# A change to a kernel

A Trainium2 kernel in raw Bass. Each change is traced through the code before it is run; then its result is given, and at the end why.

## The inputs

From the reference program:

~~~python
kernel_name = 'mk_decoder_postln_d1_seqx_r4_260e45'
~~~

The reference program's inputs, by name, type and shape:

~~~text
x: float32 [4, 512, 512]
ctx_1024: float32 [4, 512, 256]
L0_attn_w_qkv: float32 [512, 1536]
L0_attn_w_o: float32 [512, 512]
L0_xattn_Wq: float32 [128, 256]
L0_xattn_bq: float32 [128]
L0_xattn_Wk: float32 [128, 256]
L0_xattn_bk: float32 [128]
L0_ffn_w_gate: float32 [2048, 512]
L0_ffn_w_up: float32 [2048, 512]
L0_ffn_w_down: float32 [512, 2048]
~~~

## The kernel

This version passes the check below. Parts that the changes do not touch are left out, as marked.

~~~python
from contextlib import ExitStack
import numpy as np
import concourse.bass as bass
from concourse import mybir
F32 = mybir.dt.float32
F32R = mybir.dt.float32r
BF16 = mybir.dt.bfloat16
ALU = mybir.AluOpType
ACT = mybir.ActivationFunctionType
AX_X = mybir.AxisListType.X
P = 128
B, T, D = 4, 512, 512
C = 256
H, DH = 16, 32
HG = P // DH
NG = H // HG
TT = T // P
KD = D // P
KC = C // P
FF = 2048
# ... lines 21 to 27 left out
SCALE = 1.0 / float(np.sqrt(np.float32(DH)))
FWHT_SCALE = float(np.float32(1.0 / np.sqrt(FF)))
NTILES = B * T // P
CONST = {"ident": (0, 128), "mask_s": (128, 384), "mask_st": (384, 640), "h128": (640, 768), "h16": (768, 896)}
NCONST = 896
# ... lines 33 to 51 left out
        self.place = {n: i + 1 for i, n in enumerate(self.names)}
        assert len(self.place) == len(self.names)
        self.n = len(self.names)
    def after(self, name, turn=0, primed=0):
        return turn * self.n + (self.place[name] + primed)
def wait_apart(eng, semaphore, value, passed):
    eng.wait_ge(semaphore, value)
    eng.sem_inc(passed, 1)
def prepare_weights(nc, io, const, w, scratch):
    with ExitStack() as ctx:
        def sb(name, shape, dt):
            return ctx.enter_context(nc.sbuf_tensor(name, shape, dt))
        def sem(name):
            return ctx.enter_context(nc.semaphore(name))
# ... lines 66 to 86 left out
        hi_ready = sem("w_hi_ready")
# ... lines 88 to 92 left out
        def _(sp):
# ... lines 94 to 105 left out
            sp.dma_start(raw[0][:, :].rearrange("p (r h) -> p r h", h=D),
                         io["up"].rearrange("(r p) h -> p r h", p=P)).then_inc(weight_loaded[2], 16)
            sp.wait_ge(lo_ready, 1)
            sp.dma_start(raw[1][:, :].rearrange("p (r i) -> p r i", i=FF),
                         io["down"].rearrange("(r p) i -> p r i", p=P)).then_inc(weight_loaded[3], 16)
            for k, (name, _, _) in enumerate(ffn):
                sp.wait_ge(turned_copied, NB * (k + 1))
                sp.dma_start(scratch[name], turned[k % 2][:]).then_inc(turned_stored[k], 16)
            for k in range(len(ffn)):
                sp.wait_ge(turned_stored[k], 16)
        @block.scalar
        def _(act):
# ... lines 118 to 121 left out
            act.copy(w["o_hi"][:].rearrange("p c n -> p (c n)"), raw[1][:, KD * 3 * D:]).then_inc(hi_ready, 1)
            act.wait_ge(xw_turned, 1)
            act.copy(w["x_hi"][:], xw_ps[:, :]).then_inc(hi_ready, 1)
            for k in range(len(ffn)):
                if k >= 2:
                    act.wait_ge(turned_stored[k - 2], 16)
                for n in range(NB):
# ... lines 129 to 131 left out
                    act.copy(turned[k % 2][:, n * 1024:(n + 1) * 1024], turn_ps[n % 4][:, :]).then_inc(turned_copied, 1)
        @block.vector
        def _(dve):
            links = [0]
            def link(ins):
                links[0] += 1
                ins.then_inc(chain, 1)
                dve.wait_ge(chain, links[0])
# ... lines 140 to 142 left out
            for name, dst in (("ident", "ident_b"), ("mask_s", "mask_s"), ("mask_st", "mask_st")):
                a, b = CONST[name]
                dve.tensor_copy(const[dst][:], const["f32"][:, a:b]).then_inc(consts_ready, 1)
# ... lines 146 to 150 left out
            def make_ternary(k, buf):
                link(dve.tensor_scalar(raw[buf][:], raw[buf][:], w["scale"][:, k:k + 1], ROUND, ALU.mult, ALU.add))
                if k:
                    dve.wait_ge(turned_full, NB * k)
                if k == 2:
                    for r in range(KD):
                        cols = slice(r * FF, (r + 1) * FF)
# ... lines 158 to 166 left out
            dve.wait_ge(hi_ready, 1)
            dve.tensor_tensor(w["qkv_lo"][:].rearrange("p c n -> p (c n)"), raw[1][:, 0:KD * 3 * D],
                              w["qkv_hi"][:].rearrange("p c n -> p (c n)"), ALU.subtract)
            dve.tensor_tensor(w["o_lo"][:].rearrange("p c n -> p (c n)"), raw[1][:, KD * 3 * D:],
                              w["o_hi"][:].rearrange("p c n -> p (c n)"), ALU.subtract).then_inc(lo_ready, 1)
            dve.wait_ge(hi_ready, 2)
# ... lines 173 to 182 left out
        def _(pe):
            a, b = CONST["ident"]
            ident = const["f32"][:, a:b]
            pe.wait_ge(small_loaded, 80)
            for i in range(2):
                for c in range(KC):
                    ins = pe.transpose(xw_ps[:, (i * KC + c) * P:(i * KC + c + 1) * P],
                                       xw_raw[:, i, c * P:(c + 1) * P], ident)
            ins.then_inc(xw_turned, 1)
            pe.wait_ge(consts_ready, 4)
            for k, (name, _, _) in enumerate(ffn):
# ... lines 194 to 196 left out
                for n in range(NB):
                    m = NB * k + n
                    if m >= 4:
                        pe.wait_ge(turned_copied, m - 3)
                    for j in range(8):
                        if name == "down":
                            jb, r = 2 * n + j // 4, j % 4
                            src = ternary[:, r * FF + jb * P:r * FF + (jb + 1) * P]
                        else:
                            c, r = n // 2, 8 * (n % 2) + j
                            src = ternary[:, r * D + c * P:r * D + (c + 1) * P]
                        ins = pe.transpose(turn_ps[n % 4][:, j * P:(j + 1) * P], src, const["ident_b"][:])
                    ins.then_inc(turned_full, 1)
# ... lines 210 to 291 stand in the diff
    energies = Order(n for n, _ in items if n[0] == "energy")
    tiles = Order(range(TT))
    with ExitStack() as ctx:
        def sb(name, shape, dt):
            return ctx.enter_context(nc.sbuf_tensor(name, shape, dt))
        def sem(name):
            return ctx.enter_context(nc.semaphore(name))
        x_sb = sb("x_sb", [P, TT, D], F32)
        ctx_sb = sb("ctx_sb", [P, TT, C], F32)
# ... lines 301 to 314 stand in the diff
        x_inv = sb("x_inv", [P, TT], F32)
        stats = sb("stats", [P, TT, 6], F32)
        moments = sb("moments", [P, TT, 2], F32)
        rstd = sb("rstd", [P, TT], F32)
        power = sb("power", [P, 1], F32)
# ... lines 320 to 326 stand in the diff
        hi_ready = sem("hi_ready")
# ... lines 328 to 334 stand in the diff
        x_norm_ready = sem("x_norm_ready")
        o_ready = sem("o_ready")
        o_lo_ready = sem("o_lo_ready")
        var_ready = sem("var_ready")
        power_ready = sem("power_ready")
        eps_added = sem("eps_added")
# ... lines 341 to 352 stand in the diff
            eng.wait_ge(full[k], banks[k].after(name, b))
        def wait_emptied(eng, b, *names):
            for name in names:
                k = bank_of[name]
                eng.wait_ge(emptied[k], banks[k].after(name, b, primed=1))
        @block.sync
# ... lines 359 to 394 stand in the diff
            pool.memset(power[:], -0.5).then_inc(power_ready, 1)
            pool.wait_ge(power_ready, 2)
            with pool.Fori(0, B) as b:
                for n in range(2 * TT):
                    t = n % TT
                    pool.wait_ge(var_ready, b * (2 * TT) + (n + 1))
                    pool.tensor_tensor(rstd[:, t:t + 1], moments[:, t, 1:2], eps[:], ALU.add).then_inc(eps_added, 1)
                    pool.wait_ge(eps_added, b * (2 * TT) + (n + 1))
                    pool.tensor_tensor(rstd[:, t:t + 1], rstd[:, t:t + 1], power[:], ALU.pow).then_inc(rstd_ready, 1)
        @block.scalar
        def _(act):
            with act.Fori(0, B) as b:
# ... lines 407 to 413 stand in the diff
                    if kind == "xproj":
                        i = name[1]
# ... lines 416 to 433 stand in the diff
                        t = name[1]
                        wait_full(act, b, name)
                        act.copy(v_sb[:, t, :], src[:, :]).then_inc(emptied[bank], 1)
                    if kind == "energy":
                        t = name[1]
                        act.wait_ge(x_max_ready, energies.after(name, b))
                        act.activation(e_sb[:, t // 2, t % 2, :], src[:, :], ACT.Exp, bias=x_neg_max[:, t:t + 1],
# ... lines 441 to 462 stand in the diff
                    links[0] += 1
                    ins.then_inc(chain, 1)
                    dve.wait_ge(chain, b * CHAIN + links[0])
# ... lines 466 to 480 stand in the diff
                    done = None
                    if kind == "ctxT":
                        c = name[1]
                        done = lower((ctxT[1][:, c, :], ctxT[0][:, c, :]), src[:, :], name)
                    if kind == "xproj":
                        i = name[1]
                        dve.wait_ge(hi_ready, halves.after(name, b))
                        done = dve.scalar_tensor_tensor(out=xqk[i][1], in0=src[:, :], scalar=w["bias"][:, i:i + 1],
                                                        in1=xqk[i][0], op0=ALU.add, op1=ALU.subtract)
# ... lines 490 to 500 stand in the diff
                    if kind == "x1T":
                        t = name[1]
                        done = lower((xT[1][:, :, t * P:(t + 1) * P], xT[0][:, :, t * P:(t + 1) * P]),
                                     src[:, :].rearrange("p (c l) -> p c l", c=KD), name)
                    if done is not None:
                        done.then_inc(emptied[bank], 1)
                    if kind == "energy":
# ... lines 508 to 514 stand in the diff
                    if kind == "ms":
                        g, j, a = name[1:]
                        wait_full(dve, b, name)
                        if a == 0:
                            out, value = neg_max[:, 0:2, j], src[:, :].rearrange("p (t k) -> p t k", t=2)
                        else:
                            out, value = neg_max[:, a + 1, j:j + 1], src[:, 0:(384, 512)[a - 1]]
# ... lines 522 to 551 stand in the diff
                    pe.matmul(out, lhs[1], rhs[0], start=False, stop=False)
# ... lines 553 to 562 stand in the diff
                        c = name[1]
                        if c == 0:
                            pe.wait_ge(ctx_loaded, b * 16 + 16)
                        for t in range(TT):
                            ins = pe.transpose(out[:, t * P:(t + 1) * P], ctx_sb[:, t, c * P:(c + 1) * P], ident)
                    if kind == "xproj":
                        i = name[1]
                        wait_emptied(pe, b, ("ctxT", KC - 2), ("ctxT", KC - 1))
                        for c in range(KC):
                            cols = slice((i * KC + c) * P, (i * KC + c + 1) * P)
                            ins = three_terms(out[:, :], [w["x_hi"][:, cols], w["x_lo"][:, cols]],
                                              [ctxT[0][:, c, :], ctxT[1][:, c, :]], c == 0, c == KC - 1)
                    if kind == "energy":
                        t = name[1]
                        wait_emptied(pe, b, ("xproj", 0), ("xproj", 1))
                        ins = three_terms(out[:, :], [h[:, t * P:(t + 1) * P] for h in xqk[0]], xqk[1])
                    if kind == "aT":
                        n = name[1]
                        pe.wait_ge(x_norm_ready, energies.after(("energy", TT - 1), b))
                        for t in range(TT):
                            ins = pe.transpose(out[:, t * P:(t + 1) * P], e_sb[:, t // 2, t % 2, n * P:(n + 1) * P], ident)
# ... lines 584 to 599 stand in the diff
                        for c in range(KD):
                            ins = three_terms(out[:, :], [h[:, c, t * P:(t + 1) * P] for h in xT],
                                              [w["qkv_hi"][:, c, 2 * D:], w["qkv_lo"][:, c, 2 * D:]], c == 0, c == KD - 1)
                    if kind == "ms":
                        g, j, a = name[1:]
                        if a == 0 and j == 0:
                            pe.wait_ge(stacks_loaded[g % 2], b * (2 * N_STACK) + (g // 2 + 1) * N_STACK)
                        q, k = stack[0:96, g % 2, 0, j, :], stack[0:96, g % 2, 1, j, :]
                        for t in ((0, 1), (2,), (3,))[a]:
                            n = max(256, (t + 1) * P)
                            at = 256 * t if a == 0 else 0
                            pe.matmul(out[:, at:at + n], q[:, t * P:(t + 1) * P], k[:, 0:n], start=True, stop=False)
                            lo, m = (0, 256) if t == 0 else (at + t * P, P)
                            ins = pe.matmul(out[:, lo:lo + m], ident_b, const["mask_s"][:, 0:m], start=False, stop=True)
                    if kind == "mt":
# ... lines 615 to 625 stand in the diff
                            at = 256 if kt == 3 else 0
                            pe.matmul(out[:, at:at + n], k[:, kt * P:(kt + 1) * P], q[:, T - n:T], start=True, stop=False)
# ... lines 628 to 664 stand in the diff
                        for c in range(KD):
                            ins = pe.transpose(out[:, c * P:(c + 1) * P], x_sb[:, t, c * P:(c + 1) * P], ident)
                    if kind == "xm":
                        t = name[1]
                        wait_emptied(pe, b, ("x1T", t))
# ... lines 670 to 676 stand in the diff
        def sb(name, shape, dt):
            return ctx.enter_context(nc.sbuf_tensor(name, shape, dt))
        def sem(name):
            return ctx.enter_context(nc.semaphore(name))
        gate_w = sb("gate_w", [P, KD, FF], BF16)
        up_w = sb("up_w", [P, KD, FF], BF16)
        down_w = sb("down_w", [P, FT, D], BF16)
        x2 = sb("x2", [P, NTILES, D], F32)
        x2q_f = sb("x2q_f", [P, D], F32)
        x2q = sb("x2q", [P, D], BF16)
        x2qT = sb("x2qT", [P, KD, P], BF16)
# ... lines 688 to 699 left out
        out_sb = sb("ff_out", [P, 2, D], F32)
        stats = sb("ff_stats", [P, 6], F32)
        moments = sb("ff_moments", [P, 2], F32)
        rstd = sb("ff_rstd", [P, 1], F32)
# ... lines 704 to 731 left out
        rstd_ready = sem("ff_rstd_ready")
# ... lines 733 to 735 left out
        passed = sem("ff_waits_passed")
# ... lines 737 to 739 left out
        N_QX = 7
# ... lines 741 to 753 left out
        def after(per, tile, n=0):
            return tile * per + (n + 1)
        block = ctx.enter_context(nc.Block())
        @block.sync
        def _(sp):
            sp.dma_start(x2[:, 0:1, :], scratch["x2"][0:1].rearrange("n p d -> p n d")).then_inc(x2_loaded[0], 16)
            sp.dma_start(gate_w[:].rearrange("p c n -> p (c n)"), scratch["gate"]).then_inc(ffn_loaded[0], 16)
            sp.dma_start(up_w[:].rearrange("p c n -> p (c n)"), scratch["up"]).then_inc(ffn_loaded[0], 16)
            sp.dma_start(x2[:, 1:, :], scratch["x2"][1:].rearrange("n p d -> p n d")).then_inc(x2_loaded[1], 16)
            sp.dma_start(down_w[:].rearrange("p c n -> p (c n)"), scratch["down"]).then_inc(ffn_loaded[1], 16)
            with sp.Fori(0, NTILES // 2) as pair:
                i = pair * 2
                for t in range(2):
                    wait_apart(sp, out_ready, i + (t + 1), passed)
                    sp.dma_start(out_rows[bass.ds(i + t, 1), :, :].rearrange("o p d -> (o p) d"),
                                 out_sb[:, t, :]).then_inc(out_stored[t], 16)
            for t in range(2):
                sp.wait_ge(out_stored[t], 16 + 16 * NTILES // 2)
        @block.gpsimd
        def _(pool):
# ... lines 774 to 776 left out
            with pool.Fori(0, NTILES) as i:
                pool.wait_ge(var_ready, i + 1)
                pool.tensor_tensor(rstd[:], moments[:, 1:2], eps[:], ALU.add).then_inc(eps_added, 1)
# ... lines 780 to 782 left out
        def _(act):
# ... lines 784 to 795 left out
            def body(i, k, has_next, has_0, has_1, has_2, has_3):
# ... lines 797 to 802 left out
                def silu(n):
                    act.wait_ge(gu_full, after(NS, i, n))
                    act.wait_ge(inner_ready, i * NS + (n + 1))
                    act.activation(gated[:, n % 2, :], gu_ps[n % 2][:, 0, :], ACT.Silu,
                                   scale=row[:, k, 3:4]).then_inc(gate_read, 1)
# ... lines 808 to 847 left out
        def _(dve):
# ... lines 849 to 851 left out
            def quantise_x2(i, k, first):
                c = lambda n: row[:, k, n:n + 1]
                x = x2[:, bass.ds(i, 1), :].rearrange("p o d -> p (o d)")
                at = i * N_QX
                step = [0]
                def link(ins):
                    step[0] += 1
                    ins.then_inc(x_chain, 1)
                    dve.wait_ge(x_chain, at + step[0])
# ... lines 861 to 872 left out
            def body(i, k, has_next, has_0, has_1, has_2, has_3):
# ... lines 874 to 890 left out
                step = [0]
                def link(ins):
                    step[0] += 1
                    ins.then_inc(y_chain, 1)
                    dve.wait_ge(y_chain, (i - 2) * N_QY + step[0])
# ... lines 896 to 959 left out
        def _(pe):
            a, b = CONST["ident"]
            ident = const["f32"][:, a:b]
# ... lines 963 to 974 left out
            def body(i, k, has_next, has_0, has_1, has_2, has_3):
# ... lines 976 to 1023 left out
                def turn_y2q(tile, n):
# ... lines 1025 to 1029 left out
                    for j in range(8):
                        cols = slice((8 * n + j) * P, (8 * n + j + 1) * P)
# ... lines 1032 to 1089 left out
def decoder_layer(nc, io):
    with ExitStack() as ctx:
        def sb(name, shape, dt):
            return ctx.enter_context(nc.sbuf_tensor(name, shape, dt))
        const = {"f32": sb("const_f32", [P, NCONST], F32), "ident_b": sb("ident_b", [P, P], BF16),
                 "mask_s": sb("mask_s", [P, 256], BF16), "mask_st": sb("mask_st", [P, 256], BF16),
                 "ones32": sb("ones32", [P, DH], F32)}
        w = {"inv": sb("w_inv", [P, 4], F32), "scale": sb("w_scale", [P, 4], F32), "bias": sb("bias", [P, 2], F32)}
        scratch = {"gate": nc.dram_tensor("gate_ternary", (P, KD * FF), BF16).ap(),
                   "up": nc.dram_tensor("up_ternary", (P, KD * FF), BF16).ap(),
                   "down": nc.dram_tensor("down_ternary", (P, FT * D), BF16).ap(),
                   "x2": nc.dram_tensor("x2_rows", (NTILES, P, D), F32).ap()}
        with ExitStack() as inner:
            for name, shape in (("qkv", [P, KD, 3 * D]), ("o", [P, KD, D]), ("x", [P, 2 * C])):
                for half in ("hi", "lo"):
                    w[f"{name}_{half}"] = inner.enter_context(nc.sbuf_tensor(f"w_{name}_{half}", shape, F32R))
# ... lines 1106 to 1111 left out
def kernel(**inputs):
# ... lines 1113 to 1117 left out
    arrays, io = {}, {}
    for name, short in zip(_INS, _SHORT):
        a = _np.ascontiguousarray(inputs[name])
        arrays[f"in_{name}"] = a
        io[short] = nc.dram_tensor(f"in_{name}", a.shape, _mybir.dt.from_np(a.dtype), kind="ExternalInput").ap()
    arrays["in_constants"] = constants()
    io["consts"] = nc.dram_tensor("in_constants", (P, NCONST), F32, kind="ExternalInput").ap()
    io["out"] = nc.dram_tensor("out_0", (B, T, D), F32, kind="ExternalOutput").ap()
# ... lines 1126 to 1128 left out
~~~

## The check

Each version is built for the chip and then run in the instruction-level simulator with its race detector on. The run must end, and the outputs must be finite and agree with the reference within bounds. A version can fail by a data race, a semaphore race, a deadlock, NaN or inf, wrong values, a read of memory that it has not written, or a refusal by the build. The simulator fills memory that was never written with NaN and refuses most reads of bytes that still belong to an earlier tile. The race detector takes semaphore waits and drains, with what follows from them, as order. Queue order serves between TensorE's matmuls and transposes, except in the row-tile case below; on another engine it does not order a compute instruction's write after an earlier compute instruction's read, whatever the distance. It also counts as data races, when nothing orders them, two engines on one PSUM bank and 32-partition quadrant, reads included; two matmuls from different row tiles of one tiling mode into one bank and quadrant; and two Pool instructions in which different Q7 cores both read or both write the same 16 partitions, the cores being counted from each operand's start partition. A wait on an engine's compute instruction covers its earlier compute instructions. Most reads of SBUF or PSUM bytes last written under another tensor's name are refused, padding included.

## Change 1, to the kernel above

~~~diff
--- before.py
+++ after.py
@@ -210,82 +210,95 @@
 W0, W1, M0, M1, S0, S1, OB, DB = range(8)
 def attention_items():
     work = []
-    flip = [0]
-    def item(*name, bank=None):
-        if bank is None:
-            bank = (W0, W1)[flip[0] % 2]
-            flip[0] += 1
-        work.append((name, bank))
-    mflip = [0]
-    def max_scores(g, j):
-        for a in range(3):
-            item("ms", g, j, a, bank=(M0, M1)[mflip[0] % 2])
-            mflip[0] += 1
-    sflip = [0]
-    def scores(g, j):
-        for a in range(3):
-            item("st", g, j, a, bank=(S0, S1)[sflip[0] % 2])
-            sflip[0] += 1
+    turns = {}
+    def bank_in(ring):
+        turns[ring] = turns.get(ring, -1) + 1
+        return ring[turns[ring] % len(ring)]
+    start, wide, m_ring, s_ring = (W0, W1, M0, M1, S0, S1), (W0, W1), (M0, M1), (S0, S1)
+    def item(*name, ring=start, bank=None, parts=1):
+        bank = bank_in(ring) if bank is None else bank
+        return [(name, bank, k, parts) for k in range(parts)]
+    def step(*name):
+        work.append((name, None, 0, 1))
     for c in range(KC):
-        item("ctxT", c)
-    item("xproj", 0)
-    item("xproj", 1)
-    for c in range(KD):
-        item("xT", c)
-    item("proj", 0, 0)
-    item("proj", 0, 1)
-    item("energy", 0)
-    item("energy", 1)
-    item("v", 0)
-    max_scores(0, 0)
-    item("energy", 2)
-    max_scores(0, 1)
-    item("energy", 3)
-    max_scores(0, 2)
-    item("v", 1)
-    max_scores(0, 3)
-    item("mt", 0)
-    item("proj", 1, 0)
-    item("proj", 1, 1)
+        work.extend(item("ctxT", c))
+    work.extend(item("xT", 0))
+    work.extend(item("xT", 1))
+    work.extend(item("xproj", 0))
+    work.extend(item("xT", 2))
+    work.extend(item("xT", 3))
+    work.extend(item("xproj", 1))
+    for i in range(2):
+        work.extend(item("proj", 0, i))
+        step("proj_out", 0, i)
+    for t in range(TT):
+        work.extend(item("energy", t))
+        work.extend(item("v", t))
+        if t:
+            step("e_norm", t - 1)
+    step("e_norm", TT - 1)
+    filler = []
+    for i in range(2):
+        filler += item("proj", 1, i, ring=wide, parts=3)
+    for k in range(3 * HG):
+        work.extend(item("ms", 0, k // 3, k % 3, ring=m_ring))
+        if k % 2 == 1:
+            work.append(filler.pop(0))
+    work.extend(item("mt", 0, ring=m_ring))
     for n in range(TT):
-        item("aT", n)
-    item("v", 2)
-    item("v", 3)
-    before = None
+        work.extend(item("aT", n, bank=(S0, S1, M1, M0)[n]))
+        if n < 2:
+            step("proj_out", 1, n)
+    wo = [item("wo", t, bank=(W0, W1, M0, M1)[t], parts=NG) for t in range(TT)]
     for g in range(NG):
-        for j in range(HG):
-            scores(g, j)
-            if before:
-                work.append((("av",) + before, None))
-                if before[1] == HG - 1:
-                    work.append((("av_end", before[0]), None))
-            before = (g, j)
-            if g + 1 < NG:
-                if j == 1:
-                    max_scores(g + 1, 0)
-                    max_scores(g + 1, 1)
-                if j == 2:
-                    max_scores(g + 1, 2)
-                    max_scores(g + 1, 3)
-                if j == 3:
-                    item("mt", g + 1)
-            if g + 2 < NG and j == 3:
-                item("proj", g + 2, 0)
-                item("proj", g + 2, 1)
-    work.append((("av",) + before, None))
-    work.append((("av_end", before[0]), None))
+        filler = [[] for _ in range(3 * HG)]
+        if g + 2 < NG:
+            parts = item("proj", g + 2, 0, ring=wide, parts=3) + item("proj", g + 2, 1, ring=wide, parts=3)
+            for k in range(6):
+                filler[k] = [parts[k]]
+        if g == NG - 2:
+            for k, t, part in ((1, 0, 0), (2, 1, 0), (5, 0, 1), (7, 1, 1)):
+                filler[k] = [wo[t][part]]
+        if g == NG - 1:
+            for k, (t, part) in enumerate(((2, 0), (2, 1), (3, 0), (3, 1))):
+                filler[k + 1] = [wo[t][part]]
+            for t in range(TT):
+                filler[t + 7] = [wo[t][2]]
+        for k in range(3 * HG):
+            unit, j = divmod(k, HG)
+            work.extend(item("st", g, j, unit, ring=s_ring))
+            work.extend(filler[k])
+            if k == 3 and g:
+                step("o_out", g - 1)
+            if k >= 6 and g + 1 < NG:
+                for m in (2 * (k - 6), 2 * (k - 6) + 1):
+                    work.extend(item("ms", g + 1, m // 3, m % 3, ring=m_ring))
+            if k in (7, 8) and g + 2 < NG:
+                step("proj_out", g + 2, k - 7)
+            if k in (5, 9):
+                step("av", g, (k - 5) // 4)
+        if g + 1 < NG:
+            work.extend(item("mt", g + 1, ring=m_ring))
+        step("av", g, 2)
+        step("av_end", g)
+    step("o_out", NG - 1)
     for t in range(TT):
-        work.append((("wo_a", t), None))
-    for t in range(TT):
-        item("wo", t, bank=(M0, M1, S0, S1)[t])
-    for t in range(TT):
-        item("x1T", t)
-        item("xm", t)
+        work.append(wo[t][NG - 1])
+    x1T = [item("x1T", t, ring=s_ring)[0] for t in range(TT)]
+    xm = [item("xm", t, bank=(W0, W1, M0, M1)[t])[0] for t in range(TT)]
+    for n in ("add 0", "add 1", "norm 0", "x1T 0", "add 2", "norm 1", "x1T 1", "add 3", "norm 2", "x1T 2", "norm 3", "xm 0", "x1T 3",
+              "xm 1", "xadd 0", "xm 2", "xadd 1", "xnorm 0", "xm 3", "xadd 2", "xnorm 1", "xadd 3", "xnorm 2", "xnorm 3"):
+        kind, t = n.split()
+        if kind in ("x1T", "xm"):
+            work.append({"x1T": x1T, "xm": xm}[kind][int(t)])
+        else:
+            step(kind, int(t))
     return work
 def is_split(name):
-    return name[0] in ("ctxT", "xproj", "xT", "proj", "mt", "aT", "av_end", "x1T")
+    return name[0] in ("ctxT", "xproj", "xT", "proj_out", "mt", "aT", "o_out", "x1T")
 def attention(nc, io, const, w, scratch):
-    items = attention_items()
+    steps = attention_items()
+    items = [(n, b) for n, b, k, parts in steps if k == parts - 1]
     banks = [Order(n for n, b in items if b == k) for k in range(6)]
     bank_of = {n: b for n, b in items if b is not None}
     halves = Order(n for n, _ in items if is_split(n))
@@ -301,14 +314,12 @@
         xT = [sb(f"xT_{h}", [P, KD, T], F32R) for h in ("hi", "lo")]
         stack = sb("stack", [P, 2, 2, HG, T], F32R)
         stage = sb("stage", [P, 2, 2, T], F32R)
-        shift = sb("shift", [HG, 2, T], F32R)
         v_sb = sb("v_sb", [P, TT, D], F32)
-        p_sb = sb("p_sb", [P, 2, 1408], F32)
+        p_sb = sb("p_sb", [P, 2, HG, T], F32)
         oT = sb("oT", [P, 2, NG, T], F32R)
         aT = [sb(f"aT_{h}", [P, TT, T], F32R) for h in ("hi", "lo")]
-        den_inv = sb("den_inv", [P, T], F32)
         o_f32 = sb("o_f32", [P, T], F32)
-        out_sb = sb("out_sb", [P, 2, D], F32)
+        out_sb = sb("out_sb", [P, TT, D], F32)
         neg_max = sb("neg_max", [P, TT, HG], F32)
         x_neg_max = sb("x_neg_max", [P, TT], F32)
         x_sum = sb("x_sum", [P, TT], F32)
@@ -320,7 +331,7 @@
         eps = sb("eps", [P, 1], F32)
         ctxT = [oT[:, h, 0:KC, :] for h in range(2)]
         xqk = [[oT[:, h, 2 + i, :] for h in range(2)] for i in range(2)]
-        e_sb = p_sb[:, :, 0:1024].rearrange("p a (b n) -> p a b n", b=2)
+        e_sb = p_sb[:, :, 0:2, :]
         ps = [ctx.enter_context(nc.psum_tensor(f"bank{k}", [P, 512], F32)) for k in range(8)]
         full = [sem(f"full{k}") for k in range(6)]
         emptied = [sem(f"emptied{k}") for k in range(6)]
@@ -328,7 +339,6 @@
         x_loaded = sem("x_loaded")
         ctx_loaded = sem("ctx_loaded")
         stacks_loaded = [sem(f"stacks_loaded{k}") for k in range(2)]
-        shift_loaded = sem("shift_loaded")
         stack_ones = sem("stack_ones")
         av_done = sem("av_done")
         x_max_ready = sem("x_max_ready")
@@ -341,12 +351,12 @@
         rstd_ready = sem("rstd_ready")
         x1_ready = sem("x1_ready")
         x2_ready = sem("x2_ready")
-        x2_stored = [sem(f"x2_stored{k}") for k in range(2)]
+        x2_stored = [sem(f"x2_stored{k}") for k in range(TT)]
         passed = sem("waits_passed")
         chain = sem("attention_chain")
         CHAIN = TT + NG + 2 * TT
-        N_STACK = 6 * HG * 16
-        N_SHIFT = 2 * HG * 16
+        N_STACK = 3 * HG * 16
+        UNITS = 3 * NG
         block = ctx.enter_context(nc.Block())
         def wait_full(eng, b, name):
             k = bank_of[name]
@@ -359,36 +369,48 @@
         def _(sp):
             def load_stacks(b, g):
                 for i in range(2):
-                    if i == 0 and g >= 2:
-                        k = bank_of[("st", g - 2, HG - 1, 2)]
-                        wait_apart(sp, full[k], banks[k].after(("st", g - 2, HG - 1, 2), b), passed)
-                    wait_emptied(sp, b, ("proj", g, i))
-                    for j in range(HG):
-                        rows = slice(DH * j, DH * (j + 1))
-                        for place, half in enumerate(((0, 0, 1), (0, 1, 0))[i]):
-                            sp.dma_start(stack[DH * place:DH * (place + 1), g % 2, i, j, :].bitcast(F32),
-                                         stage[rows, i, half, :].bitcast(F32)).then_inc(stacks_loaded[g % 2], 16)
-            def load_shift(b, g):
-                wait_emptied(sp, b, ("mt", g))
-                for half in range(2):
-                    for j in range(HG):
-                        sp.dma_start(stack[96 + half:97 + half, g % 2, 0, j, :].bitcast(F32),
-                                     shift[j:j + 1, half, :].bitcast(F32)).then_inc(shift_loaded, 16)
-            with sp.Fori(0, B) as b:
+                    at = bank_of[("proj", g, i)]
+                    wait_apart(sp, emptied[at], banks[at].after(("proj", g, i), b, primed=1), passed)
+                if g >= 2:
+                    last = ("st", g - 2, HG - 1, 2)
+                    wait_apart(sp, full[bank_of[last]], banks[bank_of[last]].after(last, b), passed)
+                halves_of_both = stage[:].rearrange("p i h t -> p (i h) t")
+                for j in range(HG):
+                    for place, pair in enumerate((slice(0, 3, 2), slice(0, 4, 3), slice(1, 3))):
+                        sp.dma_start(stack[DH * place:DH * (place + 1), g % 2, :, j, :].bitcast(F32),
+                                     halves_of_both[DH * j:DH * (j + 1), pair, :].bitcast(F32)).then_inc(stacks_loaded[g % 2], 16)
+            def load_ctx(b):
                 sp.dma_start(ctx_sb[:], io["ctx"][bass.ds(b, 1), :, :].rearrange("o (t p) c -> p (o t) c", p=P)).then_inc(ctx_loaded, 16)
-                sp.dma_start(x_sb[:], io["x"][bass.ds(b, 1), :, :].rearrange("o (t p) d -> p (o t) d", p=P)).then_inc(x_loaded, 16)
+            def load_x(b, t):
+                sp.dma_start(x_sb[:, t, :], io["x"][bass.ds(b, 1), t * P:(t + 1) * P, :].rearrange("o p d -> (o p) d")).then_inc(x_loaded, 16)
+            def body(b, more):
                 for name, _ in items:
-                    if name[0] == "proj" and name[2] == 1:
+                    if name[0] == "proj_out" and name[2] == 1 and name[1] < 2:
                         load_stacks(b, name[1])
-                    if name[0] == "mt":
-                        load_shift(b, name[1])
-                    if name[0] == "xm":
+                    if name[0] == "av_end" and name[1] + 2 < NG:
+                        load_stacks(b, name[1] + 2)
+                    if name == ("av_end", 0) and more:
+                        k = bank_of[("ctxT", KC - 1)]
+                        wait_apart(sp, full[k], banks[k].after(("ctxT", KC - 1), b), passed)
+                        load_ctx(b + 1)
+                    if name[0] == "xnorm":
                         t = name[1]
                         wait_apart(sp, x2_ready, tiles.after(t, b), passed)
                         sp.dma_start(scratch["x2"][bass.ds(b * TT + t, 1), :, :].rearrange("o p d -> (o p) d"),
-                                     out_sb[:, t % 2, :]).then_inc(x2_stored[t % 2], 16)
-            for k in range(2):
-                sp.wait_ge(x2_stored[k], 16 + 16 * B * TT // 2)
+                                     out_sb[:, t, :]).then_inc(x2_stored[t], 16)
+                    if name[0] == "xadd" and more:
+                        t = name[1]
+                        k = bank_of[("xm", t)]
+                        wait_apart(sp, emptied[k], banks[k].after(("xm", t), b, primed=1), passed)
+                        load_x(b + 1, t)
+            load_ctx(0)
+            for t in range(TT):
+                load_x(0, t)
+            with sp.Fori(0, B - 1) as b:
+                body(b, True)
+            body(B - 1, False)
+            for t in range(TT):
+                sp.wait_ge(x2_stored[t], 16 * B)
         @block.gpsimd
         def _(pool):
             pool.memset(eps[:], LN_EPS).then_inc(power_ready, 1)
@@ -407,7 +429,7 @@
                 for name, bank in items:
                     kind = name[0]
                     src = ps[bank] if bank is not None else None
-                    if is_split(name) and kind != "av_end":
+                    if is_split(name) and bank is not None:
                         wait_full(act, b, name)
                     if kind == "ctxT":
                         act.copy(ctxT[0][:, name[1], :], src[:, :]).then_inc(hi_ready, 1)
@@ -416,18 +438,21 @@
                         act.activation(xqk[i][0], src[:, :], ACT.Identity, bias=w["bias"][:, i:i + 1]).then_inc(hi_ready, 1)
                     if kind == "xT":
                         act.copy(xT[0][:, name[1], :], src[:, :]).then_inc(hi_ready, 1)
-                    if kind == "proj":
+                    if kind == "proj_out":
                         g, i = name[1:]
-                        act.copy(stage[:, i, 0, :], src[:, :]).then_inc(hi_ready, 1)
+                        wait_full(act, b, ("proj", g, i))
+                        if g and i == 0:
+                            act.wait_ge(stacks_loaded[(g - 1) % 2], b * (2 * N_STACK) + ((g - 1) // 2 + 1) * N_STACK)
+                        act.copy(stage[:, i, 0, :], ps[bank_of[("proj", g, i)]][:, :]).then_inc(hi_ready, 1)
                     if kind == "mt":
-                        act.copy(shift[:, 0, :], src[0:HG, :]).then_inc(hi_ready, 1)
+                        act.copy(stack[96:96 + HG, name[1] % 2, 0, 0, :], src[96:96 + HG, :]).then_inc(hi_ready, 1)
                     if kind == "aT":
                         act.copy(aT[0][:, name[1], :], src[:, :]).then_inc(hi_ready, 1)
                     if kind == "x1T":
                         t = name[1]
                         act.copy(xT[0][:, :, t * P:(t + 1) * P],
                                  src[:, :].rearrange("p (c l) -> p c l", c=KD)).then_inc(hi_ready, 1)
-                    if kind == "av_end":
+                    if kind == "o_out":
                         act.wait_ge(o_ready, b * NG + (name[1] + 2))
                         act.copy(oT[:, 0, name[1], :], o_f32[:]).then_inc(hi_ready, 1)
                     if kind == "v":
@@ -441,22 +466,22 @@
                                        accum_out=x_sum[:, t:t + 1]).then_inc(emptied[bank], 1)
                     if kind == "st":
                         g, j, a = name[1:]
-                        s = HG * g + j
-                        if a == 0 and s >= 2:
-                            act.wait_ge(av_done, b * H + (s - 1))
+                        u = 3 * g + a
+                        if j == 0 and u >= 2:
+                            act.wait_ge(av_done, b * UNITS + (u - 1))
                         wait_full(act, b, name)
-                        lo, n = ((0, 512), (512, 384), (896, 512))[a]
-                        act.activation(p_sb[:, s % 2, lo:lo + n], src[:, 0:n], ACT.Exp, scale=SCALE).then_inc(emptied[bank], 1)
+                        n = (512, 384, 512)[a]
+                        act.activation(p_sb[:, u % 2, j, 0:n], src[:, 0:n], ACT.Exp, scale=SCALE).then_inc(emptied[bank], 1)
         @block.vector
         def _(dve):
-            dve.memset(stack[96:128, :, :, :, :].bitcast(F32), 0.0).then_inc(stack_ones, 1)
-            dve.wait_ge(stack_ones, 1)
-            dve.memset(stack[96:98, :, 1, :, :].bitcast(F32), 1.0).then_inc(stack_ones, 1)
+            dve.memset(stack[96:128, :, 0, :, :].bitcast(F32), 0.0).then_inc(stack_ones, 1)
+            a, _ = CONST["ident"]
+            for j in range(HG):
+                dve.tensor_copy(stack[96:128, :, 1, j, :],
+                                const["f32"][96:128, a + 96 + j:a + 97 + j].to_broadcast([32, 2, T])).then_inc(stack_ones, 1)
             for k in range(6):
                 dve.sem_inc(emptied[k], 1)
             dve.sem_inc(o_ready, 1)
-            for k in range(2):
-                dve.sem_inc(x2_stored[k], 16)
             with dve.Fori(0, B) as b:
                 links = [0]
                 def link(ins):
@@ -466,15 +491,14 @@
                 def lower(out, src, name):
                     dve.wait_ge(hi_ready, halves.after(name, b))
                     return dve.tensor_tensor(out[0], src, out[1], ALU.subtract)
-                norms = [0]
-                def layer_norm(t, out, value):
+                def row_moments(t, value):
                     links[0] += 1
                     dve.bn_stats(stats[:, t, :], value).then_inc(chain, 1)
                     wait_apart(dve, chain, b * CHAIN + links[0], passed)
                     dve.bn_aggr(moments[:, t, :], stats[:, t, :]).then_inc(var_ready, 1)
-                    norms[0] += 1
-                    dve.wait_ge(rstd_ready, b * (2 * TT) + norms[0])
-                    return dve.tensor_scalar(out, value, moments[:, t, 0:1], rstd[:, t:t + 1], ALU.subtract, ALU.mult)
+                def normalise(n, t, value):
+                    dve.wait_ge(rstd_ready, b * (2 * TT) + (n + 1))
+                    return dve.tensor_scalar(value, value, moments[:, t, 0:1], rstd[:, t:t + 1], ALU.subtract, ALU.mult)
                 for name, bank in items:
                     kind = name[0]
                     src = ps[bank] if bank is not None else None
@@ -490,11 +514,15 @@
                     if kind == "xT":
                         c = name[1]
                         done = lower((xT[1][:, c, :], xT[0][:, c, :]), src[:, :], name)
-                    if kind == "proj":
-                        i = name[2]
-                        done = lower((stage[:, i, 1, :], stage[:, i, 0, :]), src[:, :], name)
+                    if kind == "proj_out":
+                        g, i = name[1:]
+                        at = bank_of[("proj", g, i)]
+                        lower((stage[:, i, 1, :], stage[:, i, 0, :]), ps[at][:, :], name).then_inc(emptied[at], 1)
                     if kind == "mt":
-                        done = lower((shift[:, 1, :], shift[:, 0, :]), src[0:HG, :], name)
+                        dve.wait_ge(hi_ready, halves.after(name, b))
+                        for j in range(1, HG):
+                            done = dve.tensor_copy(stack[96:96 + HG, name[1] % 2, 0, j, :],
+                                                   stack[96:96 + HG, name[1] % 2, 0, 0, :])
                     if kind == "aT":
                         n = name[1]
                         done = lower((aT[1][:, n, :], aT[0][:, n, :]), src[:, :], name)
@@ -508,7 +536,9 @@
                         t = name[1]
                         wait_full(dve, b, name)
                         dve.tensor_reduce(x_neg_max[:, t:t + 1], src[:, :], AX_X, ALU.max, negate=True).then_inc(x_max_ready, 1)
-                        wait_emptied(dve, b, name)
+                    if kind == "e_norm":
+                        t = name[1]
+                        wait_emptied(dve, b, ("energy", t))
                         link(dve.reciprocal(x_inv[:, t:t + 1], x_sum[:, t:t + 1]))
                         e = e_sb[:, t // 2, t % 2, :]
                         dve.tensor_scalar(e, e, x_inv[:, t:t + 1], None, ALU.mult).then_inc(x_norm_ready, 1)
@@ -522,30 +552,39 @@
                         dve.tensor_reduce(out, value, AX_X, ALU.max, negate=True).then_inc(emptied[bank], 1)
                     if kind == "av_end":
                         g = name[1]
-                        dve.wait_ge(av_done, b * H + HG * (g + 1))
-                        link(dve.reciprocal(den_inv[:], ps[DB][:, :]))
-                        dve.tensor_tensor(o_f32[:], ps[OB][:, :], den_inv[:], ALU.mult).then_inc(o_ready, 1)
+                        dve.wait_ge(av_done, b * UNITS + 3 * (g + 1))
+                        link(dve.reciprocal(o_f32[:], ps[DB][:, :]))
+                        dve.tensor_tensor(o_f32[:], ps[OB][:, :], o_f32[:], ALU.mult).then_inc(o_ready, 1)
+                    if kind == "o_out":
+                        g = name[1]
                         lower((oT[:, 1, g, :], oT[:, 0, g, :]), o_f32[:], name).then_inc(o_lo_ready, 1)
-                    if kind == "wo":
-                        t = name[1]
-                        wait_full(dve, b, name)
-                        dve.tensor_tensor(x_sb[:, t, :], src[:, :], x_sb[:, t, :], ALU.add).then_inc(emptied[bank], 1)
-                        wait_emptied(dve, b, name)
-                        layer_norm(t, x_sb[:, t, :], x_sb[:, t, :]).then_inc(x1_ready, 1)
-                    if kind == "xm":
-                        t = name[1]
-                        wait_full(dve, b, name)
-                        dve.wait_ge(x2_stored[t % 2], b * (16 * TT // 2) + 16 * (t // 2 + 1))
-                        dve.tensor_tensor(out_sb[:, t % 2, :], src[:, :], x_sb[:, t, :], ALU.add).then_inc(emptied[bank], 1)
-                        wait_emptied(dve, b, name)
-                        layer_norm(t, out_sb[:, t % 2, :], out_sb[:, t % 2, :]).then_inc(x2_ready, 1)
+                    if kind == "add":
+                        t = name[1]
+                        wait_full(dve, b, ("wo", t))
+                        at = bank_of[("wo", t)]
+                        dve.tensor_tensor(x_sb[:, t, :], ps[at][:, :], x_sb[:, t, :], ALU.add).then_inc(emptied[at], 1)
+                        wait_emptied(dve, b, ("wo", t))
+                        row_moments(t, x_sb[:, t, :])
+                    if kind == "norm":
+                        t = name[1]
+                        normalise(t, t, x_sb[:, t, :]).then_inc(x1_ready, 1)
+                    if kind == "xadd":
+                        t = name[1]
+                        wait_full(dve, b, ("xm", t))
+                        at = bank_of[("xm", t)]
+                        dve.tensor_tensor(out_sb[:, t, :], ps[at][:, :], x_sb[:, t, :], ALU.add).then_inc(emptied[at], 1)
+                        wait_emptied(dve, b, ("xm", t))
+                        row_moments(t, out_sb[:, t, :])
+                    if kind == "xnorm":
+                        t = name[1]
+                        normalise(TT + t, t, out_sb[:, t, :]).then_inc(x2_ready, 1)
                 assert links[0] == CHAIN
         @block.tensor
         def _(pe):
             a, b_ = CONST["ident"]
             ident = const["f32"][:, a:b_]
             ident_b = const["ident_b"][:]
-            pe.wait_ge(stack_ones, 2)
+            pe.wait_ge(stack_ones, 1 + HG)
             with pe.Fori(0, B) as b:
                 def three_terms(out, lhs, rhs, start=True, stop=True):
                     pe.matmul(out, lhs[0], rhs[1], start=start, stop=False)
@@ -553,10 +592,10 @@
                     return pe.matmul(out, lhs[0], rhs[0], start=False, stop=stop)
                 def halves_of(pair, *index):
                     return [h[index] for h in pair]
-                for name, bank in items:
+                for name, bank, part, parts in steps:
                     kind = name[0]
                     out = ps[bank] if bank is not None else None
-                    if bank is not None and kind not in ("av_end", "wo"):
+                    if bank is not None and part == 0:
                         pe.wait_ge(emptied[bank], banks[bank].after(name, b))
                     ins = None
                     if kind == "ctxT":
@@ -584,16 +623,19 @@
                     if kind == "xT":
                         c = name[1]
                         if c == 0:
-                            pe.wait_ge(x_loaded, b * 16 + 16)
+                            pe.wait_ge(x_loaded, b * (16 * TT) + 16 * TT)
                         for t in range(TT):
                             ins = pe.transpose(out[:, t * P:(t + 1) * P], x_sb[:, t, c * P:(c + 1) * P], ident)
                     if kind == "proj":
                         g, i = name[1:]
                         cols = slice(i * D + g * P, i * D + (g + 1) * P)
                         wait_emptied(pe, b, ("xT", KD - 2), ("xT", KD - 1))
-                        for c in range(KD):
-                            ins = three_terms(out[:, :], [w["qkv_hi"][:, c, cols], w["qkv_lo"][:, c, cols]],
-                                              [h[:, c, :] for h in xT], c == 0, c == KD - 1)
+                        terms = [(c, l, r) for c in range(KD) for l, r in ((0, 1), (1, 0), (0, 0))]
+                        each = len(terms) // parts
+                        wq = (w["qkv_hi"], w["qkv_lo"])
+                        for c, l, r in terms[part * each:(part + 1) * each]:
+                            ins = pe.matmul(out[:, :], wq[l][:, c, cols], xT[r][:, c, :], start=(c, l, r) == terms[0],
+                                            stop=(c, l, r) == terms[-1])
                     if kind == "v":
                         t = name[1]
                         wait_emptied(pe, b, ("xT", KD - 2), ("xT", KD - 1))
@@ -615,11 +657,12 @@
                         g = name[1]
                         wait_emptied(pe, b, ("ms", g, HG - 1, 1), ("ms", g, HG - 1, 2))
                         for t in range(TT):
-                            ins = pe.transpose(out[0:HG, t * P:(t + 1) * P], neg_max[:, t, :], ident)
+                            ins = pe.matmul(out[96:96 + HG, t * P:(t + 1) * P], neg_max[:, t, :], ident, start=True, stop=True)
                     if kind == "st":
                         g, j, a = name[1:]
                         if a == 0 and j == 0:
-                            pe.wait_ge(shift_loaded, b * (NG * N_SHIFT) + (g + 1) * N_SHIFT)
+                            pe.wait_ge(hi_ready, halves.after(("mt", g), b))
+                            wait_emptied(pe, b, ("mt", g))
                         q, k = stack[:, g % 2, 0, j, :], stack[:, g % 2, 1, j, :]
                         for kt in ((0,), (1,), (2, 3))[a]:
                             n = (512, 384, 256, 256)[kt]
@@ -628,37 +671,28 @@
                             m = 256 if kt == 3 else P
                             ins = pe.matmul(out[:, at:at + m], ident_b, const["mask_st"][:, 256 - m:256], start=False, stop=True)
                     if kind == "av":
-                        g, j = name[1:]
-                        s = HG * g + j
-                        if s == 0:
-                            wait_emptied(pe, b, ("v", TT - 2), ("v", TT - 1))
-                        if j == 0:
+                        g, u = name[1:]
+                        if g == 0:
+                            wait_emptied(pe, b, *[("v", t) for t in ((0,), (1,), (2, 3))[u]])
+                        if u == 0:
                             pe.wait_ge(o_ready, b * NG + (g + 1))
-                        wait_emptied(pe, b, ("st", g, j, 1), ("st", g, j, 2))
-                        rows = slice(DH * j, DH * (j + 1))
-                        for kt in range(TT):
-                            lo = (0, 512, 896, 896 + 256 + 128)[kt]
+                        wait_emptied(pe, b, ("st", g, HG - 2, u), ("st", g, HG - 1, u))
+                        for kt in ((0,), (1,), (2, 3))[u]:
+                            lo = 384 if kt == 3 else 0
                             n = T - kt * P
-                            pr = p_sb[:, s % 2, lo:lo + n]
-                            pe.matmul(ps[OB][rows, kt * P:T], v_sb[:, kt, s * DH:(s + 1) * DH], pr, start=(kt == 0), stop=(kt == TT - 1))
-                            last = pe.matmul(ps[DB][rows, kt * P:T], const["ones32"][:], pr,
-                                             start=(kt == 0), stop=(kt == TT - 1))
+                            for bk in (OB, DB):
+                                for j in range(HG):
+                                    head = HG * g + j
+                                    left = v_sb[:, kt, head * DH:(head + 1) * DH] if bk == OB else const["ones32"][:]
+                                    last = pe.matmul(ps[bk][DH * j:DH * (j + 1), kt * P:T], left,
+                                                     p_sb[:, (3 * g + u) % 2, j, lo:lo + n], start=(kt == 0), stop=(kt == TT - 1))
                         last.then_inc(av_done, 1)
-                    if kind in ("wo_a", "wo"):
-                        t = name[1]
-                        bk = bank_of[("wo", t)]
-                        if kind == "wo_a":
-                            pe.wait_ge(emptied[bk], banks[bk].after(("wo", t), b))
-                            pe.wait_ge(o_lo_ready, b * NG + (NG - 1))
-                            groups = range(NG - 1)
-                        else:
-                            pe.wait_ge(o_lo_ready, b * NG + NG)
-                            groups = [NG - 1]
-                        for g in groups:
-                            ins = three_terms(ps[bk][:, :], [oT[:, h, g, t * P:(t + 1) * P] for h in range(2)],
-                                              [w["o_hi"][:, g, :], w["o_lo"][:, g, :]], g == 0, g == NG - 1)
-                        if kind == "wo_a":
-                            ins = None
+                    if kind == "wo":
+                        t = name[1]
+                        g = part
+                        pe.wait_ge(o_lo_ready, b * NG + (g + 1))
+                        ins = three_terms(out[:, :], [oT[:, h, g, t * P:(t + 1) * P] for h in range(2)],
+                                          [w["o_hi"][:, g, :], w["o_lo"][:, g, :]], g == 0, g == NG - 1)
                     if kind == "x1T":
                         t = name[1]
                         pe.wait_ge(x1_ready, tiles.after(t, b))
@@ -670,7 +704,7 @@
                         for c in range(TT):
                             ins = three_terms(out[:, :], [h[:, c, t * P:(t + 1) * P] for h in xT],
                                               [h[:, c, :] for h in aT], c == 0, c == TT - 1)
-                    if ins is not None:
+                    if ins is not None and part == parts - 1:
                         ins.then_inc(full[bank], 1)
 def feed_forward(nc, io, const, w, scratch):
     with ExitStack() as ctx:
~~~

### Trace

1. Hunks in order.
   - Schedule: `attention_items` gains rings, multi-part matmul groups (`proj` in 3 parts, `wo` in NG=4) and bankless steps (`proj_out`, `e_norm`, `o_out`, `add`, `norm`, `xadd`, `xnorm`). `is_split` now names `proj_out` and `o_out`.
   - Buffers: `shift` and `den_inv` go; `p_sb` is [P,2,HG,T]; `out_sb` grows from 2 to TT slots.
   - Semaphores: `shift_loaded` goes; `x2_stored` becomes TT semaphores; N_STACK is 192; UNITS is 12.
   - SP: 12 stack DMAs per group; ctx and x are prefetched for the next batch; x2 stores use slot t; the last body is peeled.
   - ACT: `proj_out`, `mt` and `o_out` change; `st` is counted by unit.
   - DVE: stack rows 96:128 get selectors; the priming of `x2_stored` goes; layer norm is split; the wait on `x2_stored` goes.
   - PE: `mt` is a matmul to partitions 96:100; `av` goes by unit; `wo` goes by part.

2. Space. Constants take 4992 bytes and the small w tensors 40. The f32r weights take 49152+16384+4096 = 69632. Attention takes x 8192, ctx 4096, xT 16384, stack 32768, stage 8192, v 8192, p 16384, oT 16384, aT 16384, o_f32 2048, out 8192, which is 137216, plus 264 of small tensors. The sum is 212144. The Trainium skill's SBUF page gives about 208 KiB usable, so it fits with several hundred bytes over.

3. Banks. The start ring gives ctxT W0,W1; xT0 M0; xT1 M1; xproj0 S0; xT2 S1; xT3 W0; xproj1 W1; proj(0) M0,M1; then energy and v alternately from S0, ending with v3 on S1. Twelve `ms` and `mt(0)` run over M0,M1, with `mt(0)` on M0; aT takes S0,S1,M1,M0. Could a multi-part group meet another user of its bank? `proj(3)` finishes within g=1, and `wo[0]`, `wo[1]` begin on W0,W1 at g=2, k=1,2. `wo[2]`, `wo[3]` begin on M0,M1 at g=3, after `mt(3)`. `part == 0` waits for `emptied`, and only the last part raises `full`. This closes.

4. Stage and stack. Pairs 0:3:2, 0:4:3 and 1:3 of (i h) give (q hi,k hi), (q hi,k lo), (q lo,k hi), the old placement. Can ACT overwrite `stage` under a DMA? For `proj_out(1,0)` it waits `stacks_loaded[0]` at b*384+192, and for g=2 `stacks_loaded[1]` at b*384+192, the full counts. For g=0 of a later batch, PE's `ms(3)` waited for the last load, and the new `proj` full follows it. For the stack slot, g=2 waits the full of `st(0,3,2)`. Closed.

5. Rows 96:128. Selector j is ident[96:128, 96+j], so k row 96+j is 1 and q row 96+j holds head j's shift. `mt` writes 96:100 by a plain matmul of `neg_max` with `ident`. ACT copies to j=0, DVE waits `hi_ready` and copies j=1..3, and PE waits `hi_ready` and `emptied`. Rows 100..127 of q come from the memset; `stack_ones` reaches 1+4=5, which PE awaits. Dropping the low half of the shift changes numerator and denominator alike. Closed; how `to_broadcast` treats the [32,1] slice is not printed.

6. Units. `st` unit u≥2 waits `av_done >= 12b+u-1`. For u=2 that is 1, from `av(0,0)` placed at k=5, ahead of k=8. For u=3 it is 2, from k=9. `av(1,0)` needs `o_ready` 2, from `av_end(0)`, which stands before. `av` units read keys (0), (1), (2,3) at offsets 0,0,(0,384), which match ACT's lengths 512,384,512. No cycle appears.

7. `o_f32`. Can the reciprocal of `av_end(g)` overwrite it while the earlier `o_out(g-1)` subtract still reads it on DVE? For g=1,2 later `ms` increments are awaited by PE's `mt` before `av(g,2)`, and DVE waits `av_done`. For g=3 `wo[t][2]` waits `o_lo_ready` 3 before `av(3,2)`. In the next batch `wo` part 3 gives the order. Closed.

8. Layer norm. DVE raises `var_ready` for add 0..3 and then xadd 0..3; Pool's n takes t=n%4 in that order. `normalise(TT+t, ...)` waits n+1. The chain count is 4+4+8 = 16, equal to CHAIN. bn_aggr's overwrite of `moments` follows the `chain` wait, which covers the earlier normalise. Closed.

9. Prefetch of x. `load_x(b+1,t)` waits `emptied` of `xm(t)`, raised by the xadd that reads `x_sb[:, t, :]`; PE's transposes of it precede. PE waits 64(b+1), the full count of four loads. ctx waits the full of `ctxT(1)`. Closed.

10. `out_sb`. Does anything hold batch b+1's xadd until batch b's store has read slot t? The store is `sp.dma_start(scratch["x2"]..., out_sb[:, t, :]).then_inc(x2_stored[t], 16)`. The next writer of the same bytes is `dve.tensor_tensor(out_sb[:, t, :], ps[at][:, :], x_sb[:, t, :], ALU.add)`. The old line `dve.wait_ge(x2_stored[t % 2], ...)` is removed with its priming. The four slots separate tiles of one batch only: t=0 of batch 0 and t=0 of batch 1 share slot 0. The only remaining wait is `sp.wait_ge(x2_stored[t], 16 * B)`, value 64, after all four batches.

11. Is there an indirect order? xadd waits `full` of `xm`, which leads back to PE and to loads SP issued later. SP's `wait_apart(sp, x2_ready, ...)` orders the store after the norm, not its completion. The x loads are awaited on `x_loaded` and the stack loads on `stacks_loaded`; neither is the store's semaphore. The Trainium skill's DMA page says DMAs through one engine or queue are not ordered for a kernel author, and that the completion semaphore is the ordering available. The page also says a later descriptor's completion implies earlier reads on that engine's queue are done, which makes a real clash improbable in time. The check, however, counts semaphore waits and what follows from them, and no wait meets this store before batch 1. The SP Fori shows no drain. The access pair is therefore unordered, first for slot 0 at b=1.

12. Weighing. Space, banks, stage reuse, unit counts and `o_f32` close. The one fault found is DVE's write to `out_sb` in the next batch against the previous batch's store still reading it. It is unordered on every schedule, whatever the distance. The forecast is a data race, with a remaining chance that the checker takes order from later DMAs on the same queue.

Verdict before the run: it fails with a data race (chance of passing: 17 in 100).

### Result

The version passed the check.

## Why change 1 passed

A near version failed with a data race:

~~~text
PsumBankConflict: PSUM bank conflict (core 0): Activation READ(bank2) and the earlier DVE READ(bank2) both use PSUM bank 2, partitions 96-127, and nothing orders them: the earlier instruction is DVE instruction #72 and engine Activation is only synchronized with DVE instructions through #70.
Prior Instruction I-1233 : DVE TensorCopy out=[dt.float32r@stack_set+787968:[[8192, 4], [1, 512]]] in=[dt.float32@bank2_set+49152:[[512, 4], [1, 512]]]  update:S[emptied2]++1
Current Instruction I-842 : ACT TensorCopy wait:S[full2]>=R[Activation_tmp_839] out=[dt.float32r@stack_set+786432:[[8192, 4], [1, 512]]] in=[dt.float32@bank2_set+49152:[[512, 4], [1, 512]]] 
~~~

From that version to this one:

~~~diff
--- before.py
+++ after.py
@@ -258,5 +258,5 @@
                 filler[k] = [parts[k]]
         if g == NG - 2:
-            for k, (t, part) in enumerate(((0, 0), (0, 1), (1, 0), (1, 1))):
+            for k, t, part in ((1, 0, 0), (2, 1, 0), (5, 0, 1), (7, 1, 1)):
                 filler[k] = [wo[t][part]]
         if g == NG - 1:
@@ -446,7 +446,5 @@
                         act.copy(stage[:, i, 0, :], ps[bank_of[("proj", g, i)]][:, :]).then_inc(hi_ready, 1)
                     if kind == "mt":
-                        for j in range(2):
-                            ins = act.copy(stack[96:96 + HG, name[1] % 2, 0, j, :], src[96:96 + HG, :])
-                        ins.then_inc(hi_ready, 1)
+                        act.copy(stack[96:96 + HG, name[1] % 2, 0, 0, :], src[96:96 + HG, :]).then_inc(hi_ready, 1)
                     if kind == "aT":
                         act.copy(aT[0][:, name[1], :], src[:, :]).then_inc(hi_ready, 1)
@@ -522,7 +520,8 @@
                         lower((stage[:, i, 1, :], stage[:, i, 0, :]), ps[at][:, :], name).then_inc(emptied[at], 1)
                     if kind == "mt":
-                        wait_full(dve, b, name)
-                        for j in range(2, HG):
-                            done = dve.tensor_copy(stack[96:96 + HG, name[1] % 2, 0, j, :], src[96:96 + HG, :])
+                        dve.wait_ge(hi_ready, halves.after(name, b))
+                        for j in range(1, HG):
+                            done = dve.tensor_copy(stack[96:96 + HG, name[1] % 2, 0, j, :],
+                                                   stack[96:96 + HG, name[1] % 2, 0, 0, :])
                     if kind == "aT":
                         n = name[1]
~~~

The `mt` evacuation could break most easily. ACT and DVE both fill q rows 96:100 from one PSUM result. In the near version ACT copied j=0,1 and DVE, after only `wait_full(dve, b, name)`, copied j=2,3, both from `src[96:96 + HG, :]`. Nothing ordered the two engines. The message names I-842 (j=0, waiting on `full2`) and I-1233 (offset 787968, j=3, raising `emptied2`): reads of bank 2, partitions 96-127. The PSUM page states the rule: two engines may not access one bank and quadrant together, two reads included.

Here ACT alone reads the bank. `dve.wait_ge(hi_ready, halves.after(name, b))` orders DVE's copies, which read `stack[96:96 + HG, name[1] % 2, 0, 0, :]`, after ACT's write. DVE's last copy then raises `emptied`.

`out_sb` also holds, likely by DMA order. The batch's stores precede the next batch's stack loads on SP's queue. Store (128 partitions) and stack load (32) both give k=16, so they use the same engines. The DMA page says that when a later descriptor completes, an earlier one on that engine's queue has finished reading. PE waits `stacks_loaded`, and DVE's `wait_full` on `ms` carries that to the next `xadd`. No message shows this modelling.

On a chip. No chip run of this version is shown, and a pass in the simulator leaves that open.

The trace in hindsight. Step 11 went wrong. It cited the rule that a later descriptor's completion means earlier reads are done, then dismissed it as making a clash "improbable in time" and concluded "no wait meets this store before batch 1". The hazard is a write after a read, the case that this rule covers. It was assumed that only the store's own `x2_stored` could give order.

The code showed the path: `load_stacks(b, name[1])` follows the previous batch's stores on SP; PE waits `stacks_loaded[g % 2]` for all 192 of group 0; DVE waits for the `ms` results before any `xadd`. Steps 10 and 12 fall with it: the removed wait was not the only order, and the access was not unordered "on every schedule".

Step 5 described the correct `mt` sequence but tested only the data, never whether ACT and DVE could both read the bank. The other recounted figures, 212144 bytes included, hold.

To carry over. When a change drops a wait on a DMA store before its source buffer is rewritten, look for a later DMA on the same queue and engines whose full count reaches the writer; that covers the store's read. When two engines share the evacuation of a PSUM bank, check order even between their reads.
